# Context scores: on-chip transposes replaced by a pre-transposed DRAM copy, with the context and ctxT pools resized

A Trainium2 kernel in Tile, reviewed for correctness before it was run.

## The reference

~~~python
import numpy as np
import jax
import jax.numpy as jnp
def _softmax(x, axis=-1):
    return jax.nn.softmax(x, axis=axis)
def _gelu(x):
    return jax.nn.gelu(x, approximate=True)
def _silu(x):
    return jax.nn.silu(x)
def _sigmoid(x):
    return jax.nn.sigmoid(x)
def _layernorm(x, axis=-1, eps=1e-05):
    m = jnp.mean(x, axis=axis, keepdims=True)
    v = jnp.var(x, axis=axis, keepdims=True)
    return (x - m) / jnp.sqrt(v + eps)
def _scatter_add(tgt, idx, src, axis=0):
    return tgt.at[idx].add(src)
def _segment_sum(src, seg, n):
    return jax.ops.segment_sum(src, seg, n)
kernel_name = 'mk_perceiver_d1_seqx_r2_31ae89'
def setup_inputs(seed: int=0):
    np.random.seed(seed)
    _w = jnp.asarray
    def _rec_inputs():
        import jax
        import jax.numpy as jnp
        _rk = jax.random.key(seed)
        x = -0.0003929 + 0.9999 * jax.random.normal(jax.random.fold_in(_rk, 1), (16, 128, 512), jnp.float32)
        _lenS = 128 - jax.random.randint(jax.random.fold_in(_rk, 7), (16,), 0, max(1, 128 // 4) + 1, jnp.int32)
        _lenS2 = 2048 - jax.random.randint(jax.random.fold_in(_rk, 8), (16,), 0, max(1, 2048 // 4) + 1, jnp.int32)
        _ctx_1024P = jax.random.normal(jax.random.fold_in(_rk, 11), (16, 16, 512), jnp.float32)
        _ctx_1024c = jax.random.dirichlet(jax.random.fold_in(_rk, 511), 0.3 * jnp.ones((16,), jnp.float32), (16, 2048))
        _ctx_1024t = jnp.einsum('bsk,bkd->bsd', _ctx_1024c, _ctx_1024P)
        _ctx_1024t = _ctx_1024t * jax.lax.rsqrt(jnp.mean(jnp.square(_ctx_1024t)) + 1e-12) * 0.953939
        ctx_1024 = 4.13588e-05 + 0.999923 * (_ctx_1024t + 0.3 * jax.random.normal(jax.random.fold_in(_rk, 611), (16, 2048, 512), jnp.float32))
        return (x, ctx_1024)
    x, ctx_1024 = _rec_inputs()
    def _L0_xattn_setup():
        import jax, jax.numpy as jnp
        import numpy as np
        key = jax.random.key(seed)
        k1, k2 = jax.random.split(key)
        B, L, V, D = (8, 1024, 512, 512)
        hidden_states = jax.random.normal(k1, (B, L, D), dtype=jnp.float32)
        visual_hidden_state = jax.random.normal(k2, (B, V, D), dtype=jnp.float32)
        return {'hidden_states': hidden_states, 'visual_hidden_state': visual_hidden_state}
    _L0_xattn_all = _L0_xattn_setup()
    _L0_xattn_in = {k: v for k, v in _L0_xattn_all.items() if k in ()}
    del _L0_xattn_all
    def _L0_attn_setup():
        import jax, jax.numpy as jnp
        import numpy as np
        import math
        B, T, C = (2, 1024, 512)
        H, L = (16, 64)
        DH = C // H
        DHE = DH // 2
        THETA = 10000.0
        def _rope_cache(t, dim):
            inv_freq = 1.0 / THETA ** (jnp.arange(0, dim, 2, dtype=jnp.float32) / dim)
            freqs = jnp.arange(t, dtype=jnp.float32)[:, None] * inv_freq[None, :]
            emb = jnp.concatenate((freqs, freqs), axis=-1)
            return (jnp.cos(emb), jnp.sin(emb))
        def _apply_rope(x, cos, sin):
            x1 = x[..., 0::2]
            x2 = x[..., 1::2]
            rot = jnp.stack((-x2, x1), axis=-1).reshape(x.shape)
            return x * cos[None, None] + rot * sin[None, None]
        key = jax.random.key(seed)
        ks = jax.random.split(key, 10)
        s = 0.02
        return {'x': jax.random.normal(ks[0], (B, T, C), jnp.float32), 'Wq_down': jax.random.normal(ks[1], (C, H * L), jnp.float32) * s, 'Wk_down': jax.random.normal(ks[2], (C, H * L), jnp.float32) * s, 'Wv_down': jax.random.normal(ks[3], (C, H * L), jnp.float32) * s, 'Wq_up_c': jax.random.normal(ks[4], (L, DHE), jnp.float32) * s, 'Wq_up_e': jax.random.normal(ks[5], (L, DHE), jnp.float32) * s, 'Wk_up_c': jax.random.normal(ks[6], (L, DHE), jnp.float32) * s, 'Wk_up_e': jax.random.normal(ks[7], (L, DHE), jnp.float32) * s, 'Wv_up': jax.random.normal(ks[8], (L, DH), jnp.float32) * s, 'Wc': jax.random.normal(ks[9], (C, C), jnp.float32) * s}
    _L0_attn_all = _L0_attn_setup()
    _L0_attn_in = {k: v for k, v in _L0_attn_all.items() if k in ('Wq_down', 'Wk_down', 'Wv_down', 'Wq_up_c', 'Wq_up_e', 'Wk_up_c', 'Wk_up_e', 'Wv_up', 'Wc')}
    del _L0_attn_all
    def _L0_ffn_setup():
        import jax, jax.numpy as jnp
        import numpy as np
        B, L, H = (8, 1024, 512)
        E, K, R = (8, 2, 64)
        def _gates(cls_tok, Wr):
            logits = cls_tok @ Wr.T
            top_vals, top_idx = jax.lax.top_k(logits, K)
            neg_inf = jnp.full_like(logits, -jnp.inf)
            rows = jnp.arange(logits.shape[0])[:, None]
            masked = neg_inf.at[rows, top_idx].set(top_vals)
            return jax.nn.softmax(masked, axis=-1)
        key = jax.random.key(seed)
        k1, k2, k3, k4 = jax.random.split(key, 4)
        x = jax.random.normal(k1, (B, L, H), dtype=jnp.float32)
        Wr = jax.random.normal(k2, (E, H), dtype=jnp.float32) * (1.0 / np.sqrt(H))
        A = jax.random.normal(k3, (E, R, H), dtype=jnp.float32) * (1.0 / np.sqrt(H))
        Bw = jax.random.normal(k4, (E, H, R), dtype=jnp.float32) * (1.0 / np.sqrt(R))
        return {'x': x, 'Wr': Wr, 'A': A, 'Bw': Bw}
    _L0_ffn_all = _L0_ffn_setup()
    _L0_ffn_in = {k: v for k, v in _L0_ffn_all.items() if k in ('Wr', 'A', 'Bw')}
    del _L0_ffn_all
    return {'x': x, 'ctx_1024': ctx_1024, 'L0_attn_Wq_down': _L0_attn_in['Wq_down'], 'L0_attn_Wk_down': _L0_attn_in['Wk_down'], 'L0_attn_Wv_down': _L0_attn_in['Wv_down'], 'L0_attn_Wq_up_c': _L0_attn_in['Wq_up_c'], 'L0_attn_Wq_up_e': _L0_attn_in['Wq_up_e'], 'L0_attn_Wk_up_c': _L0_attn_in['Wk_up_c'], 'L0_attn_Wk_up_e': _L0_attn_in['Wk_up_e'], 'L0_attn_Wv_up': _L0_attn_in['Wv_up'], 'L0_attn_Wc': _L0_attn_in['Wc'], 'L0_ffn_Wr': _L0_ffn_in['Wr'], 'L0_ffn_A': _L0_ffn_in['A'], 'L0_ffn_Bw': _L0_ffn_in['Bw']}
def reference(x, ctx_1024, L0_attn_Wq_down, L0_attn_Wk_down, L0_attn_Wv_down, L0_attn_Wq_up_c, L0_attn_Wq_up_e, L0_attn_Wk_up_c, L0_attn_Wk_up_e, L0_attn_Wv_up, L0_attn_Wc, L0_ffn_Wr, L0_ffn_A, L0_ffn_Bw):
    import jax
    import jax.numpy as jnp
    def _L0_xattn_ref(hidden_states, visual_hidden_state):
        import jax, jax.numpy as jnp
        import numpy as np
        scores = jnp.einsum('bld,bvd->blv', hidden_states, visual_hidden_state)
        probs = jax.nn.softmax(scores, axis=-1)
        return jnp.einsum('blv,bvd->bld', probs, visual_hidden_state)
    def _L0_attn_ref(x, Wq_down, Wk_down, Wv_down, Wq_up_c, Wq_up_e, Wk_up_c, Wk_up_e, Wv_up, Wc):
        import jax, jax.numpy as jnp
        import numpy as np
        import math
        B, T, C = (2, 1024, 512)
        H, L = (16, 64)
        DH = C // H
        DHE = DH // 2
        THETA = 10000.0
        def _rope_cache(t, dim):
            inv_freq = 1.0 / THETA ** (jnp.arange(0, dim, 2, dtype=jnp.float32) / dim)
            freqs = jnp.arange(t, dtype=jnp.float32)[:, None] * inv_freq[None, :]
            emb = jnp.concatenate((freqs, freqs), axis=-1)
            return (jnp.cos(emb), jnp.sin(emb))
        def _apply_rope(x, cos, sin):
            x1 = x[..., 0::2]
            x2 = x[..., 1::2]
            rot = jnp.stack((-x2, x1), axis=-1).reshape(x.shape)
            return x * cos[None, None] + rot * sin[None, None]
        b, t, c = x.shape
        q_lat = (x @ Wq_down).reshape(b, t, H, L)
        k_lat = (x @ Wk_down).reshape(b, t, H, L)
        v_lat = (x @ Wv_down).reshape(b, t, H, L)
        q_c = jnp.einsum('bthl,ld->bhtd', q_lat, Wq_up_c)
        q_e = jnp.einsum('bthl,ld->bhtd', q_lat, Wq_up_e)
        k_c = jnp.einsum('bthl,ld->bhtd', k_lat, Wk_up_c)
        k_e = jnp.einsum('bthl,ld->bhtd', k_lat, Wk_up_e)
        v = jnp.einsum('bthl,ld->bhtd', v_lat, Wv_up)
        cos, sin = _rope_cache(t, DHE)
        q = jnp.concatenate([q_c, _apply_rope(q_e, cos, sin)], axis=-1)
        k = jnp.concatenate([k_c, _apply_rope(k_e, cos, sin)], axis=-1)
        scale = 1.0 / math.sqrt(DH)
        scores = jnp.einsum('bhqd,bhkd->bhqk', q, k) * scale
        causal = jnp.tril(jnp.ones((t, t), dtype=bool))
        scores = jnp.where(causal[None, None], scores, -jnp.inf)
        att = jax.nn.softmax(scores, axis=-1)
        y = jnp.einsum('bhqk,bhkd->bhqd', att, v)
        y = y.transpose(0, 2, 1, 3).reshape(b, t, c)
        return y @ Wc
    def _L0_ffn_ref(x, Wr, A, Bw):
        import jax, jax.numpy as jnp
        import numpy as np
        B, L, H = (8, 1024, 512)
        E, K, R = (8, 2, 64)
        def _gates(cls_tok, Wr):
            logits = cls_tok @ Wr.T
            top_vals, top_idx = jax.lax.top_k(logits, K)
            neg_inf = jnp.full_like(logits, -jnp.inf)
            rows = jnp.arange(logits.shape[0])[:, None]
            masked = neg_inf.at[rows, top_idx].set(top_vals)
            return jax.nn.softmax(masked, axis=-1)
        gates = _gates(x[:, 0, :], Wr)
        mid = jnp.einsum('blh,erh->belr', x, A)
        expert_out = jnp.einsum('belr,ehr->belh', mid, Bw)
        weighted = jnp.einsum('be,belh->blh', gates, expert_out)
        return x + weighted
    x = x + _L0_xattn_ref(_layernorm(x, axis=-1), ctx_1024)
    x = x + _L0_attn_ref(_layernorm(x, axis=-1), L0_attn_Wq_down, L0_attn_Wk_down, L0_attn_Wv_down, L0_attn_Wq_up_c, L0_attn_Wq_up_e, L0_attn_Wk_up_c, L0_attn_Wk_up_e, L0_attn_Wv_up, L0_attn_Wc)
    x = x + _L0_ffn_ref(_layernorm(x, axis=-1), L0_ffn_Wr, L0_ffn_A, L0_ffn_Bw)
    return x
_drawn_inputs = setup_inputs
def setup_inputs(seed=0):
    import zlib
    import numpy as np
    out = dict(_drawn_inputs(seed))
    spreads = {}
    factors = {'L0_attn_Wq_down': 8.0,
     'L0_attn_Wk_down': 8.0,
     'L0_attn_Wv_down': 8.0,
     'L0_attn_Wq_up_c': 8.0,
     'L0_attn_Wq_up_e': 8.0,
     'L0_attn_Wk_up_c': 8.0,
     'L0_attn_Wk_up_e': 8.0,
     'L0_attn_Wc': 8.0}
    for name, (base, spread) in spreads.items():
        noise = np.random.default_rng([zlib.crc32(name.encode()), seed]).standard_normal(out[name].shape)
        drawn = base * np.exp(spread * noise) if base else spread * noise
        out[name] = jnp.asarray(drawn.astype(out[name].dtype))
    for name, factor in factors.items():
        out[name] = (out[name] * factor).astype(out[name].dtype)
    return out
~~~

## The kernel before

This version passed the check below.

~~~python
import math
from contextlib import ExitStack
import numpy as np
import concourse.bass as bass
import concourse.tile as tile
from concourse import bacc, mybir
from concourse._compat import with_exitstack
from concourse.bass_utils import run_bass_kernel_spmd
F32 = mybir.dt.float32
AF = mybir.ActivationFunctionType
ALU = mybir.AluOpType
AX = mybir.AxisListType
PSUM = bass.MemoryType.PSUM
P = 128
B, S, V, D = 16, 128, 2048, 512
H, L, DH = 16, 64, 32
DE = DH // 2
E, R = 8, 64
KC = D // P
VC = V // 512
HC = H // 4
GB = 2
EPS = 1e-5
SCALE = 1.0 / math.sqrt(DH)
NEG = -1e30
C_ID, C_MASK, C_COS, C_SIN, C_BLK, C_RANK = 0, 128, 256, 272, 288, 292
C_N = 300
def constants():
    c = np.zeros((P, C_N), np.float32)
    c[:, C_ID : C_ID + P] = np.eye(P)
    c[:, C_MASK : C_MASK + P] = np.where(np.tril(np.ones((S, S), bool)), 0.0, NEG)
    inv = (1.0 / np.float32(10000.0) ** (np.arange(0, DE, 2, dtype=np.float32) / DE)).astype(np.float32)
    freqs = np.arange(S, dtype=np.float32)[:, None] * inv[None, :]
    emb = np.concatenate((freqs, freqs), axis=-1)
    c[:, C_COS : C_COS + DE] = np.cos(emb)
    c[:, C_SIN : C_SIN + DE] = np.sin(emb) * np.tile(np.array([-1.0, 1.0], np.float32), DE // 2)
    c[:, C_BLK : C_BLK + 4] = np.arange(P)[:, None] // 32 == np.arange(4)[None, :]
    c[:, C_RANK : C_RANK + E] = np.arange(E, 0, -1)
    return c
@with_exitstack
def perceiver_block(ctx: ExitStack, tc: tile.TileContext, io: dict, out: bass.AP):
    nc = tc.nc
    const = ctx.enter_context(tc.tile_pool(name="const", bufs=1))
    p1 = ctx.enter_context(tc.tile_pool(name="p1", bufs=1))
    p2 = ctx.enter_context(tc.tile_pool(name="p2", bufs=2))
    p3 = ctx.enter_context(tc.tile_pool(name="p3", bufs=3))
    p4 = ctx.enter_context(tc.tile_pool(name="p4", bufs=4))
    p6 = ctx.enter_context(tc.tile_pool(name="p6", bufs=6))
    ps_tr = ctx.enter_context(tc.tile_pool(name="ps_tr", bufs=3, space=PSUM))
    ps_sc = ctx.enter_context(tc.tile_pool(name="ps_sc", bufs=2, space=PSUM))
    ps_acc = ctx.enter_context(tc.tile_pool(name="ps_acc", bufs=3, space=PSUM))
    cst = const.tile([P, C_N], F32, name="cst")
    nc.sync.dma_start(cst, io["consts"])
    ident = cst[:, C_ID : C_ID + P]
    mhalf = const.tile([P, 1], F32, name="mhalf")
    nc.gpsimd.memset(mhalf, -0.5)
    def bank(pool, tag, name):
        return pool.tile([P, 512], F32, tag=tag, name=name)
    def layernorm(src, name):
        stats = p2.tile([P, 6], F32, tag="stats", name=f"st_{name}")
        nc.vector.bn_stats(stats, src)
        mv = p2.tile([P, 2], F32, tag="mv", name=f"mv_{name}")
        nc.vector.bn_aggr(mv, stats)
        rstd = p2.tile([P, 1], F32, tag="rstd", name=f"rs_{name}")
        nc.gpsimd.tensor_scalar_add(rstd, mv[:, 1:2], EPS)
        nc.gpsimd.tensor_tensor(rstd, rstd, mhalf, ALU.pow)
        h = p2.tile([P, D], F32, tag="h", name=f"h_{name}")
        nc.vector.tensor_scalar(h, src, mv[:, 0:1], rstd, ALU.subtract, ALU.mult)
        return h
    def transposed(src, dst, name):
        tr = bank(ps_tr, "tr", f"tr_{name}")
        for c in range(4):
            nc.tensor.transpose(tr[:, c * P : (c + 1) * P], src[:, c * P : (c + 1) * P], ident)
        nc.scalar.copy(dst, tr.rearrange("p (c t) -> p c t", c=4))
    w = {}
    def load_weights():
        for n in ("q", "k", "v"):
            w[n] = const.tile([P, KC, D], F32, name=f"w_{n}")
        w["c"] = const.tile([P, KC, D], F32, name="w_c")
        w["a"] = const.tile([P, KC, E * R], F32, name="w_a")
        w["b"] = const.tile([P, KC, D], F32, name="w_b")
        w["r"] = const.tile([P, KC, E], F32, name="w_r")
        for n in ("q", "k", "v"):
            up = const.tile([P, 2 * DH], F32, name=f"up_{n}")
            nc.vector.memset(up, 0.0)
            for j in range(2):
                rows, at = slice(j * L, (j + 1) * L), j * DH
                if n == "v":
                    nc.gpsimd.dma_start(up[rows, at : at + DH], io["Wv_up"])
                else:
                    nc.gpsimd.dma_start(up[rows, at : at + DE], io[f"W{n}_up_c"])
                    nc.gpsimd.dma_start(up[rows, at + DE : at + DH], io[f"W{n}_up_e"])
            down = []
            for g in range(2):
                pool, tag = ((p1, "att"), (p2, "sc"))[g] if n == "k" else (p6, "ctx")
                t = pool.tile([P, 4, D], F32, tag=tag, name=f"down_{n}_{g}")
                nc.gpsimd.dma_start(
                    t, io[f"W{n}_downT"][g * 512 : (g + 1) * 512].rearrange("(a p) c -> p a c", p=P)
                )
                down.append(t)
            for c in range(KC):
                ps = bank(ps_acc, "acc", f"fold_{n}_{c}")
                for pair in range(H // 2):
                    nc.tensor.matmul(
                        ps[:, pair * 2 * DH : (pair + 1) * 2 * DH],
                        down[pair // 4][:, pair % 4, c * P : (c + 1) * P],
                        up,
                        start=True,
                        stop=True,
                    )
                if c % 2:
                    nc.vector.tensor_copy(w[n][:, c, :], ps)
                else:
                    nc.scalar.copy(w[n][:, c, :], ps)
        nc.gpsimd.dma_start(w["c"], io["Wc"].rearrange("(c p) n -> p c n", p=P))
        nc.gpsimd.dma_start(w["a"], io["AT"].rearrange("(c p) n -> p c n", p=P))
        nc.gpsimd.dma_start(w["b"], io["BT"].rearrange("(c p) n -> p c n", p=P))
        nc.gpsimd.dma_start(w["r"], io["WrT"].rearrange("(c p) n -> p c n", p=P))
    state = {}
    group = {}
    waiting = []
    def front(b):
        x = p2.tile([P, D], F32, tag="x", name=f"x_{b}")
        nc.sync.dma_start(x, io["x"][b])
        cts = []
        for v in range(VC):
            ct = p6.tile([P, 4, D], F32, tag="ctx", name=f"ctx_{b}_{v}")
            nc.sync.dma_start(
                ct, io["ctx"][b, v * 512 : (v + 1) * 512].rearrange("(p j) d -> p j d", j=4)
            )
            cts.append(ct)
        h = layernorm(x, f"1_{b}")
        hT = p2.tile([P, KC, S], F32, tag="hT1", name=f"hT1_{b}")
        transposed(h, hT, f"1_{b}")
        yield
        sc = p2.tile([P, V], F32, tag="sc", name=f"sc_{b}")
        mx = p2.tile([P, VC], F32, tag="mx", name=f"mx_{b}")
        def turn(v, c):
            tr = bank(ps_tr, "tr", f"trc_{b}_{v}_{c}")
            for j in range(4):
                nc.tensor.transpose(
                    tr[:, j * P : (j + 1) * P], cts[v][:, j, c * P : (c + 1) * P], ident
                )
            t = p6.tile([P, 512], F32, tag="ctxT", name=f"ctxT_{b}_{v}_{c}")
            if c == 3:
                nc.vector.tensor_copy(t, tr)
            else:
                nc.scalar.copy(t, tr)
            return t
        order = [(v, c) for v in range(VC) for c in range(KC)]
        ahead = turn(*order[0])
        for i, (v, c) in enumerate(order):
            now = ahead
            if i + 1 < len(order):
                ahead = turn(*order[i + 1])
            if c == 0:
                ps = bank(ps_sc, "sc", f"psc_{b}_{v}")
            nc.tensor.matmul(ps, hT[:, c, :], now, start=(c == 0), stop=(c == KC - 1))
            if c == KC - 1:
                nc.vector.tensor_scalar(
                    sc[:, v * 512 : (v + 1) * 512], ps, 1.0, None, ALU.mult, ALU.max,
                    accum_out=mx[:, v : v + 1],
                )
            if c % 2:
                yield
        nm = p2.tile([P, 1], F32, tag="nm", name=f"nm_{b}")
        nc.vector.tensor_reduce(nm, mx, AX.X, ALU.max, negate=True)
        den = p2.tile([P, 1], F32, tag="den", name=f"den_{b}")
        nc.scalar.activation(sc, sc, AF.Exp, bias=nm, accum_out=den)
        rden = p2.tile([P, 1], F32, tag="rden", name=f"rden_{b}")
        nc.vector.reciprocal(rden, den)
        state[b] = (x, cts, sc, rden)
        yield
    def back(b):
        x, cts, sc, rden = state.pop(b)
        def turn(src, at, name):
            tr = bank(ps_tr, "tr", f"trp_{name}")
            for j in range(4):
                nc.tensor.transpose(
                    tr[:, j * P : (j + 1) * P], src[:, at + j * P : at + (j + 1) * P], ident
                )
            t = p3.tile([P, 4, P], F32, tag="pT", name=f"pT_{name}")
            nc.scalar.copy(t, tr.rearrange("p (j t) -> p j t", j=4))
            return t
        acc = bank(ps_acc, "acc", f"av_{b}")
        ahead = turn(sc, 0, f"{b}_0")
        for v in range(VC):
            now = ahead
            if v + 1 < VC:
                ahead = turn(sc, (v + 1) * 512, f"{b}_{v + 1}")
            for j in range(4):
                nc.tensor.matmul(
                    acc, now[:, j, :], cts[v][:, j, :],
                    start=(v == 0 and j == 0), stop=(v == VC - 1 and j == 3),
                )
            yield
        x1 = p2.tile([P, D], F32, tag="x1", name=f"x1_{b}")
        nc.vector.scalar_tensor_tensor(x1, acc, rden, x, ALU.mult, ALU.add)
        h = layernorm(x1, f"2_{b}")
        hT = p1.tile([P, KC, S], F32, tag="hT2", name=f"hT2_{b}")
        yield
        transposed(h, hT, f"2_{b}")
        qk = p1.tile([P, 2, D], F32, tag="qk", name=f"qk_{b}")
        vv = p1.tile([P, D], F32, tag="vv", name=f"vv_{b}")
        for i, n in enumerate(("q", "k", "v")):
            ps = bank(ps_acc, "acc", f"{n}_{b}")
            for c in range(KC):
                nc.tensor.matmul(ps, hT[:, c, :], w[n][:, c, :], start=(c == 0), stop=(c == KC - 1))
            nc.scalar.copy(vv if n == "v" else qk[:, i, :], ps)
            yield
        e = qk.rearrange("p i (h f) -> p (i h) f", f=DH)[:, :, DE:]
        turned = p1.tile([P, 2 * H, DE], F32, tag="turned", name=f"turned_{b}")
        for odd in range(2):
            nc.gpsimd.tensor_tensor(
                turned[:, :, odd::2],
                e[:, :, 1 - odd :: 2],
                cst[:, None, C_SIN + odd : C_SIN + DE : 2].to_broadcast([P, 2 * H, DE // 2]),
                ALU.mult,
            )
        nc.vector.tensor_tensor(
            e, e, cst[:, None, C_COS : C_COS + DE].to_broadcast([P, 2 * H, DE]), ALU.mult
        )
        nc.vector.tensor_tensor(e, e, turned, ALU.add)
        yield
        qT = p1.tile([P, HC, S], F32, tag="qT", name=f"qT_{b}")
        transposed(qk[:, 0, :], qT, f"q_{b}")
        trk = bank(ps_tr, "tr", f"trk_{b}")
        for c in range(HC):
            nc.tensor.transpose(trk[:, c * P : (c + 1) * P], qk[:, 1, c * P : (c + 1) * P], ident)
        yield
        att = p1.tile([P, H, S], F32, tag="att", name=f"att_{b}")
        for c in range(HC):
            kb = p2.tile([P, 4, S], F32, tag="kb", name=f"kb_{b}_{c}")
            nc.vector.tensor_tensor(
                kb,
                trk[:, None, c * P : (c + 1) * P].to_broadcast([P, 4, S]),
                cst[:, C_BLK : C_BLK + 4, None].to_broadcast([P, 4, S]),
                ALU.mult,
            )
            ps = bank(ps_sc, "sc", f"pss_{b}_{c}")
            nc.tensor.matmul(ps, qT[:, c, :], kb.rearrange("p h t -> p (h t)"), start=True, stop=True)
            nc.vector.tensor_tensor(
                att[:, 4 * c : 4 * c + 4, :],
                ps.rearrange("p (h t) -> p h t", h=4),
                cst[:, None, C_MASK : C_MASK + S].to_broadcast([P, 4, S]),
                ALU.add,
            )
            if c % 2:
                yield
        nmx = p2.tile([P, H], F32, tag="nmx", name=f"nmx_{b}")
        nc.vector.tensor_reduce(nmx, att, AX.X, ALU.max)
        nc.vector.tensor_scalar_mul(nmx, nmx, -SCALE)
        sm = p2.tile([P, H], F32, tag="sm", name=f"sm_{b}")
        rsm = p2.tile([P, H], F32, tag="rsm", name=f"rsm_{b}")
        for c in range(HC):
            for i in range(4 * c, 4 * c + 4):
                nc.scalar.activation(
                    att[:, i, :], att[:, i, :], AF.Exp,
                    bias=nmx[:, i : i + 1], scale=SCALE, accum_out=sm[:, i : i + 1],
                )
            hs = slice(4 * c, 4 * c + 4)
            nc.vector.reciprocal(rsm[:, hs], sm[:, hs])
            nc.vector.tensor_tensor(
                att[:, hs, :], att[:, hs, :], rsm[:, hs, None].to_broadcast([P, 4, S]), ALU.mult
            )
        yield
        flat = att.rearrange("p h t -> p (h t)")
        acc = bank(ps_acc, "acc", f"y_{b}")
        ahead = turn(flat, 0, f"a_{b}_0")
        for c in range(HC):
            now = ahead
            if c + 1 < HC:
                ahead = turn(flat, (c + 1) * 512, f"a_{b}_{c + 1}")
            for j in range(4):
                at = c * P + j * DH
                nc.tensor.matmul(
                    acc[j * DH : (j + 1) * DH, c * P : (c + 1) * P],
                    vv[:, at : at + DH], now[:, j, :], start=True, stop=True,
                )
            if c % 2:
                yield
        yT = p1.tile([P, HC, S], F32, tag="yT", name=f"yT_{b}")
        nc.scalar.copy(yT, acc.rearrange("p (c t) -> p c t", c=HC))
        acc = bank(ps_acc, "acc", f"o_{b}")
        for c in range(HC):
            nc.tensor.matmul(acc, yT[:, c, :], w["c"][:, c, :], start=(c == 0), stop=(c == HC - 1))
        x2 = p1.tile([P, D], F32, tag="x2", name=f"x2_{b}")
        nc.vector.tensor_tensor(x2, acc, x1, ALU.add)
        h = layernorm(x2, f"3_{b}")
        res = p4.tile([P, D], F32, tag="res", name=f"res_{b}")
        nc.gpsimd.tensor_tensor(res, x2, h, ALU.add)
        yield
        g = b % GB
        if g == 0:
            group["hT"] = p2.tile([P, KC, GB, S], F32, tag="hT3", name=f"hT3_{b}")
            group["res"] = []
        transposed(h, group["hT"][:, :, g, :], f"3_{b}")
        group["res"].append(res)
        yield
    def experts_in(b0):
        hT = group.pop("hT")
        lg = bank(ps_tr, "tr", f"lg_{b0}")
        for c in range(KC):
            nc.tensor.matmul(
                lg[:GB, :E], hT[:, c, :, 0], w["r"][:, c, :], start=(c == 0), stop=(c == KC - 1)
            )
        def small(n, tag):
            return p2.tile([GB, n], F32, tag=f"g_{tag}", name=f"g_{tag}_{b0}")
        rank = cst[:GB, C_RANK : C_RANK + E]
        z = small(E, "z")
        nc.vector.tensor_copy(z, lg[:GB, :E])
        top, first = [], []
        for n in range(2):
            m, key, k, one = small(1, f"m{n}"), small(E, f"key{n}"), small(1, f"k{n}"), small(E, f"one{n}")
            nc.vector.tensor_reduce(m, z, AX.X, ALU.max)
            nc.vector.scalar_tensor_tensor(key, z, m, rank, ALU.is_equal, ALU.mult)
            nc.vector.tensor_reduce(k, key, AX.X, ALU.max)
            nc.vector.tensor_scalar(one, rank, k, None, ALU.is_equal)
            top.append(m)
            first.append(one)
            if n == 0:
                rest = small(E, "rest")
                nc.vector.scalar_tensor_tensor(rest, one, -3e38, z, ALU.mult, ALU.add)
                z = rest
        nm, ex, dn = small(1, "nm"), small(1, "ex"), small(1, "dn")
        nc.vector.tensor_scalar_mul(nm, top[0], -1.0)
        nc.scalar.activation(ex, top[1], AF.Exp, bias=nm)
        nc.vector.tensor_scalar_add(dn, ex, 1.0)
        nc.vector.reciprocal(dn, dn)
        gate = small(E, "gate")
        nc.vector.scalar_tensor_tensor(gate, first[1], ex, first[0], ALU.mult, ALU.add)
        wide = p1.tile([GB, E, R], F32, tag="wide", name=f"wide_{b0}")
        nc.vector.tensor_scalar(
            wide, gate[:, :, None].to_broadcast([GB, E, R]), dn, None, ALU.mult
        )
        inner = []
        for half in range(2):
            ps = bank(ps_acc, "acc", f"mid_{b0}_{half}")
            for i in range(2):
                m = 2 * half + i
                for c in range(KC):
                    nc.tensor.matmul(
                        ps[:, i * GB * S : (i + 1) * GB * S],
                        w["a"][:, c, m * P : (m + 1) * P],
                        hT[:, c, :, :].rearrange("p g t -> p (g t)"),
                        start=(c == 0),
                        stop=(c == KC - 1),
                    )
            inner.append(ps)
        gp = bank(ps_tr, "tr", f"gp_{b0}")
        for m in range(KC):
            nc.tensor.matmul(
                gp[:, m * GB : (m + 1) * GB],
                wide.rearrange("b e r -> b (e r)")[:, m * P : (m + 1) * P],
                ident[:GB, :GB],
                start=True,
                stop=True,
            )
        gT = p2.tile([P, KC * GB], F32, tag="gT", name=f"gT_{b0}")
        nc.vector.tensor_copy(gT, gp[:, : KC * GB])
        mid = p1.tile([P, KC * GB, S], F32, tag="mid", name=f"mid_{b0}")
        for half, ps in enumerate(inner):
            at = slice(half * 2 * GB, (half + 1) * 2 * GB)
            nc.vector.tensor_tensor(
                mid[:, at, :],
                ps.rearrange("p (n t) -> p n t", t=S),
                gT[:, at, None].to_broadcast([P, 2 * GB, S]),
                ALU.mult,
            )
        waiting.append((b0, mid, group.pop("res")))
    def experts_out():
        b0, mid, res = waiting.pop()
        for g in range(GB):
            ps = bank(ps_acc, "acc", f"ffn_{b0}_{g}")
            for m in range(KC):
                nc.tensor.matmul(
                    ps, mid[:, m * GB + g, :], w["b"][:, m, :], start=(m == 0), stop=(m == KC - 1)
                )
            o = p2.tile([P, D], F32, tag="o", name=f"out_{b0}_{g}")
            nc.vector.tensor_tensor(o, ps, res[g], ALU.add)
            nc.gpsimd.dma_start(out[b0 + g], o)
    fill = (0, 0, 0, 1, 1, 0, 0, 0, 1, 1, 0, 1, 2, 0, 1, 1, 1)
    for _ in front(0):
        pass
    load_weights()
    for b in range(B):
        ahead = front(b + 1) if b + 1 < B else iter(())
        for i, _ in enumerate(back(b)):
            for _ in range(fill[i]):
                next(ahead, None)
        for _ in ahead:
            pass
        if b % GB == GB - 1:
            experts_in(b - GB + 1)
        elif waiting:
            experts_out()
    experts_out()
def kernel(**inputs):
    def laid(a):
        return np.ascontiguousarray(a)
    p = {k.removeprefix("L0_attn_").removeprefix("L0_ffn_"): np.asarray(v) for k, v in inputs.items()}
    arrays = {
        "x": laid(p["x"]),
        "ctx": laid(p["ctx_1024"]),
        "Wq_downT": laid(p["Wq_down"].T),
        "Wk_downT": laid(p["Wk_down"].T),
        "Wv_downT": laid(p["Wv_down"].T),
        "Wq_up_c": laid(p["Wq_up_c"]),
        "Wq_up_e": laid(p["Wq_up_e"]),
        "Wk_up_c": laid(p["Wk_up_c"]),
        "Wk_up_e": laid(p["Wk_up_e"]),
        "Wv_up": laid(p["Wv_up"]),
        "Wc": laid(p["Wc"]),
        "WrT": laid(p["Wr"].T),
        "AT": laid(p["A"].reshape(E * R, D).T),
        "BT": laid(p["Bw"].transpose(0, 2, 1).reshape(E * R, D)),
        "consts": constants(),
    }
    nc = bacc.Bacc("TRN2", target_bir_lowering=False, num_devices=1)
    io = {
        n: nc.dram_tensor(f"in_{n}_dram", a.shape, F32, kind="ExternalInput").ap()
        for n, a in arrays.items()
    }
    out = nc.dram_tensor("out_0_dram", (B, S, D), F32, kind="ExternalOutput").ap()
    with tile.TileContext(nc) as tc:
        perceiver_block(tc, io, out)
    r = run_bass_kernel_spmd(nc, [{f"in_{n}_dram": a for n, a in arrays.items()}], core_ids=[0])
    return r.results[0]["out_0_dram"]
~~~

## The change

The cross-attention scores need the context with its feature dimension on partitions. The previous version made that layout with TensorE transposes and PSUM evacuations. This version lays out a second copy, `ctxT`, on the host and loads it by DMA, so `front` goes straight to the score matmuls. The SBUF budget is rebalanced to suit: three 8 KiB `ctxT` tiles and five 8 KiB `ctx` tiles.

~~~diff
--- before.py
+++ after.py
@@ -44,9 +44,9 @@
     p1 = ctx.enter_context(tc.tile_pool(name="p1", bufs=1))
     p2 = ctx.enter_context(tc.tile_pool(name="p2", bufs=2))
     p3 = ctx.enter_context(tc.tile_pool(name="p3", bufs=3))
     p4 = ctx.enter_context(tc.tile_pool(name="p4", bufs=4))
-    p6 = ctx.enter_context(tc.tile_pool(name="p6", bufs=6))
+    p5 = ctx.enter_context(tc.tile_pool(name="p5", bufs=5))
     ps_tr = ctx.enter_context(tc.tile_pool(name="ps_tr", bufs=3, space=PSUM))
     ps_sc = ctx.enter_context(tc.tile_pool(name="ps_sc", bufs=2, space=PSUM))
     ps_acc = ctx.enter_context(tc.tile_pool(name="ps_acc", bufs=3, space=PSUM))
     cst = const.tile([P, C_N], F32, name="cst")
@@ -91,9 +91,9 @@
                     nc.gpsimd.dma_start(up[rows, at : at + DE], io[f"W{n}_up_c"])
                     nc.gpsimd.dma_start(up[rows, at + DE : at + DH], io[f"W{n}_up_e"])
             down = []
             for g in range(2):
-                pool, tag = ((p1, "att"), (p2, "sc"))[g] if n == "k" else (p6, "ctx")
+                pool, tag = ((p1, "att"), (p2, "sc"))[g] if n == "k" else (p5, "ctx")
                 t = pool.tile([P, 4, D], F32, tag=tag, name=f"down_{n}_{g}")
                 nc.gpsimd.dma_start(
                     t, io[f"W{n}_downT"][g * 512 : (g + 1) * 512].rearrange("(a p) c -> p a c", p=P)
                 )
@@ -121,11 +121,16 @@
     waiting = []
     def front(b):
         x = p2.tile([P, D], F32, tag="x", name=f"x_{b}")
         nc.sync.dma_start(x, io["x"][b])
+        turned_cts = []
+        for v in range(VC):
+            t = p3.tile([P, KC, 512], F32, tag="ctxT", name=f"ctxT_{b}_{v}")
+            nc.sync.dma_start(t, io["ctxT"][b, v])
+            turned_cts.append(t)
         cts = []
         for v in range(VC):
-            ct = p6.tile([P, 4, D], F32, tag="ctx", name=f"ctx_{b}_{v}")
+            ct = p5.tile([P, 4, D], F32, tag="ctx", name=f"ctx_{b}_{v}")
             nc.sync.dma_start(
                 ct, io["ctx"][b, v * 512 : (v + 1) * 512].rearrange("(p j) d -> p j d", j=4)
             )
             cts.append(ct)
@@ -134,36 +139,21 @@
         transposed(h, hT, f"1_{b}")
         yield
         sc = p2.tile([P, V], F32, tag="sc", name=f"sc_{b}")
         mx = p2.tile([P, VC], F32, tag="mx", name=f"mx_{b}")
-        def turn(v, c):
-            tr = bank(ps_tr, "tr", f"trc_{b}_{v}_{c}")
-            for j in range(4):
-                nc.tensor.transpose(
-                    tr[:, j * P : (j + 1) * P], cts[v][:, j, c * P : (c + 1) * P], ident
-                )
-            t = p6.tile([P, 512], F32, tag="ctxT", name=f"ctxT_{b}_{v}_{c}")
-            if c == 3:
-                nc.vector.tensor_copy(t, tr)
-            else:
-                nc.scalar.copy(t, tr)
-            return t
-        order = [(v, c) for v in range(VC) for c in range(KC)]
-        ahead = turn(*order[0])
-        for i, (v, c) in enumerate(order):
-            now = ahead
-            if i + 1 < len(order):
-                ahead = turn(*order[i + 1])
-            if c == 0:
-                ps = bank(ps_sc, "sc", f"psc_{b}_{v}")
-            nc.tensor.matmul(ps, hT[:, c, :], now, start=(c == 0), stop=(c == KC - 1))
-            if c == KC - 1:
-                nc.vector.tensor_scalar(
-                    sc[:, v * 512 : (v + 1) * 512], ps, 1.0, None, ALU.mult, ALU.max,
-                    accum_out=mx[:, v : v + 1],
-                )
-            if c % 2:
-                yield
+        for v in range(VC):
+            ps = bank(ps_sc, "sc", f"psc_{b}_{v}")
+            for c in range(KC):
+                nc.tensor.matmul(
+                    ps, hT[:, c, :], turned_cts[v][:, c, :], start=(c == 0), stop=(c == KC - 1)
+                )
+                if c % 2 and c < KC - 1:
+                    yield
+            nc.vector.tensor_scalar(
+                sc[:, v * 512 : (v + 1) * 512], ps, 1.0, None, ALU.mult, ALU.max,
+                accum_out=mx[:, v : v + 1],
+            )
+            yield
         nm = p2.tile([P, 1], F32, tag="nm", name=f"nm_{b}")
         nc.vector.tensor_reduce(nm, mx, AX.X, ALU.max, negate=True)
         den = p2.tile([P, 1], F32, tag="den", name=f"den_{b}")
         nc.scalar.activation(sc, sc, AF.Exp, bias=nm, accum_out=den)
@@ -401,8 +391,11 @@
     p = {k.removeprefix("L0_attn_").removeprefix("L0_ffn_"): np.asarray(v) for k, v in inputs.items()}
     arrays = {
         "x": laid(p["x"]),
         "ctx": laid(p["ctx_1024"]),
+        "ctxT": laid(
+            p["ctx_1024"].reshape(B, VC, P, 4, KC, P).transpose(0, 1, 5, 4, 3, 2)
+        ).reshape(B, VC, P, KC, 512),
         "Wq_downT": laid(p["Wq_down"].T),
         "Wk_downT": laid(p["Wk_down"].T),
         "Wv_downT": laid(p["Wv_down"].T),
         "Wq_up_c": laid(p["Wq_up_c"]),
~~~

## The check

The check is the build for the chip, then a run in the instruction-level simulator with its race detector on. The run must end, and the outputs must be finite and agree with the reference within bounds. The ways it can end:

A. it passes
B. a data race: two accesses to the same memory (SBUF, PSUM or DRAM) that nothing orders, a PSUM bank conflict among them
C. a semaphore race: a wait that different increments can meet, or an increment or clear that is not ordered with a wait and can change what the wait sees
D. deadlock or hang: instructions wait on each other for ever, whether the build finds the cycle, the simulator stops, or the run times out
E. NaN or inf turns up in an output or on the way
F. wrong values: finite, but they differ from the reference by more than the check allows
G. a read of memory that was never written or still holds another tile's data, or an access out of bounds
H. the build refuses the kernel: no space, an operand or instruction that the hardware rules do not allow, or a check of the builder such as low-precision accumulation
I. the chip stops the program with an error

## The review, before the run

**Host layout: safe.** The `ctx` load puts row `v*512 + 4p + j` at `ct[p, j, :]`. The old transpose therefore gave `t[dd, j*128+p] = ctx[v*512+4p+j, c*128+dd]`. The new `reshape(B, VC, P, 4, KC, P).transpose(0, 1, 5, 4, 3, 2)` is indexed (b, v, dd, c, j, p), and flattening j, p to 512 gives the same element. Score columns keep the order that the AV matmuls expect. Tile and DRAM slice are both `[128, 4, 512]`.

**Yields: safe.** Each v yields after c = 1 and again after the `tensor_scalar`, so there are still eight, and `fill` keeps its meaning.

**PSUM: safe on capacity.** Banks are 3 + 2 + 3 = 8. Each score group fills one bank, with `start` at c = 0 and `stop` at c = 3.

**Races: none found.** Every SBUF and PSUM tile is Tile-managed and the DRAM inputs are only read.

**SBUF space: tight.** Bytes per partition, rounding each tile to 32:
- const 51296
- p1 30720
- p2 2 × 25472 = 50944
- p3 3 × (2048 + 8192) = 30720
- p4 8192
- p5 40960

The sum is 212832. Trainium skill's SBUF page gives about 208 KiB usable, so next to nothing is spare. It appears to fit, with some risk from small hidden allocations.

**The `ctxT` ring: safe.** There are three slots for four tiles per batch. `ctxT_b_3` waits for the v = 0 score matmuls, which need only `hT` and a `ps_sc` bank.

**The `ctx` ring: the place that deserves the least trust.** `load_weights()` borrows this tag: `else (p5, "ctx")` covers the two `down` tiles of q and later those of v. It runs after `front(0)` has been drained and before `back(0)`.

The tag's first writes come in this order: `ctx_0_0`..`ctx_0_3`, `down_q_0`, `down_q_1`, `down_v_0`, `down_v_1`. The four batch-0 tiles are now read only by the AV matmuls in `back(0)`, `acc, now[:, j, :], cts[v][:, j, :]`, so they stay live through the weight folding.

With six slots, four context tiles and both q tiles fitted. The q pair was freed after its folds, and the v pair reused those slots. With five, `down_q_0` takes the last slot and `down_q_1` needs a `ctx_0_*` tile to be released.

The scheduler could help only by hoisting the AV matmuls of batch 0 above the folds, since their scores, softmax and `ps_tr` transposes do not depend on the weights. Their output, however, is `acc = bank(ps_acc, "acc", f"av_{b}")`, and every fold uses the same tag: `ps = bank(ps_acc, "acc", f"fold_{n}_{c}")`. Tiles of one tag are first written in code order, so `av_0` comes after all twelve fold tiles.

Each fold bank needs both halves (`down[pair // 4]`, pairs 0–3 and 4–7). `fold_q_0`, `fold_q_1` and `fold_q_2` can each start from `down_q_0` and occupy all three `acc` banks. None can finish, so `fold_q_3` gets no bank.

The cycle is:
- `down_q_1` needs a `ctx` slot.
- The slot needs AV of batch 0 to release `ctx_0_0`.
- AV needs an `acc` bank behind the q folds.
- The q folds need `down_q_1`.

`down_q_0` cannot be released either, because `fold_q_3` still has to read it. No engine reordering breaks this cycle, and slot assignment during the build should report it.

In steady state five slots would suffice: `ctx_{b+1}_0` takes the spare and the rest follow AV of batch b. Only the weight-loading phase needs six.

**Numerics and uninitialised reads: safe.** The score matmuls consume the same values in the same order, and each `ctxT` and `ctx` DMA fills its whole tile.

Chances: A 3%, B 1%, C 1%, D 88%, E 0.5%, F 1%, G 0.5%, H 5%, I 0%.

Forecast: D

## The result

The version deadlocked.

~~~text
DeadlockException: Deadlock detected!
Tile down_q_1_167 (needed by I-168, InstDMACopy from kernel.py::97) is waiting for a slot of tag 'ctx' of pool 'p5' (bufs=5); all of that tag's slots are held by ctx_0_0_96, ctx_0_1_98, ctx_0_2_100, ctx_0_3_102, down_q_0_165.
Tile fold_q_3_199 (needed by I-200, InstMatmult from kernel.py::104) is waiting for a slot of tag 'acc' of pool 'ps_acc' (bufs=3); all of that tag's slots are held by fold_q_0_169, fold_q_1_179, fold_q_2_189.
Tile pT_0_3_346 (needed by I-347, InstTensorCopy from kernel.py::173) is waiting for a slot of tag 'pT' of pool 'p3' (bufs=3); all of that tag's slots are held by pT_0_0_317, pT_0_1_324, pT_0_2_335.
Tile x_2_644 (needed by I-645, InstDMACopy from kernel.py::124) is waiting for a slot of tag 'x' of pool 'p2' (bufs=2); all of that tag's slots are held by x_0_86, x_1_356.
Tile ctxT_2_1_648 (needed by I-649, InstDMACopy from kernel.py::128) is waiting for a slot of tag 'ctxT' of pool 'p3' (bufs=3); all of that tag's slots are held by ctxT_1_2_362, ctxT_1_3_364, ctxT_2_0_646.
If the tiles on a line above must be live at the same time, raise bufs= for their tag or give some of them another tag.
  line 418, in kernel: with tile.TileContext(nc) as tc:
~~~

## The repair

A later version passed the same check. Against the failing version:

~~~diff
--- before.py
+++ after.py
@@ -92,7 +92,7 @@
                     nc.gpsimd.dma_start(up[rows, at + DE : at + DH], io[f"W{n}_up_e"])
             down = []
             for g in range(2):
-                pool, tag = ((p1, "att"), (p2, "sc"))[g] if n == "k" else (p5, "ctx")
+                pool, tag = ((p1, "att"), (p2, "sc"))[g] if n == "k" else (p3, "ctxT")
                 t = pool.tile([P, 4, D], F32, tag=tag, name=f"down_{n}_{g}")
                 nc.gpsimd.dma_start(
                     t, io[f"W{n}_downT"][g * 512 : (g + 1) * 512].rearrange("(a p) c -> p a c", p=P)
~~~

## Why

The fault is the smaller pool, `p5 = ctx.enter_context(tc.tile_pool(name="p5", bufs=5))`, together with the line in `load_weights` that still borrows its tag: `else (p5, "ctx")`.

In code order the tag's first writes are:
- four context tiles in `front(0)`;
- then, in `load_weights()`, `down_q_0` and `down_q_1`, followed by the two `down_v` tiles.

The first five tiles fill the five slots. The tool lists exactly these as holders: `ctx_0_0_96, ctx_0_1_98, ctx_0_2_100, ctx_0_3_102, down_q_0_165`. The waiter is `down_q_1_167`, which comes after all of them in code order.

None of the five can be released.

**The context tiles.** After the change their only readers are the AV matmuls in `back(0)`, `acc, now[:, j, :], cts[v][:, j, :]`. Those stand later in the code than `down_q_1`. Hoisting them would help, but they write `av_0`, a tile of tag `acc` in `ps_acc`. The fold tiles use that tag and come earlier in code, so `av_0` cannot get a bank before them.

**`down_q_0`.** Each fold bank reads pairs 0–3 from it and pairs 4–7 from `down_q_1` (`down[pair // 4]`). `fold_q_0`, `fold_q_1` and `fold_q_2` hold the three banks and cannot finish. `fold_q_3` must still read `down_q_0` but has no bank. This is the tool's second line.

So `down_q_1` waits for a slot, the slot waits for AV or for `fold_q_3`, and both of those wait for banks that only `down_q_1` can free.

The other three lines are consequences:
- `pT_0_3` waits for `pT_0_0`, whose readers are AV matmuls. The score transposes and three of their copies in `back(0)` were scheduled ahead of the blocked folds, but the matmuls could not be.
- `x_2` waits for `x_0`, last read by `nc.vector.scalar_tensor_tensor(x1, acc, rden, x, ALU.mult, ALU.add)`, after AV of batch 0.
- `ctxT_2_1` waits for `ctxT_1_2`. `fill` gives `front(1)` four steps before the `pss_0_*` tiles, so the third score group of batch 1 comes after them in `ps_sc`. They need the folded weights.

The previous version had six slots, enough for four context tiles and the q pair.

The repair is one line: the q and v `down` tiles move to `(p3, "ctxT")`. Both tile shapes take 8 KiB per partition, so no pool grows. The `ctxT_0_*` tiles are last read by the score matmuls of `front(0)`, which precede `load_weights()` and need no weight. All three slots can therefore drain. The q pair then fits with one slot left for `down_v_0`, and `down_v_1` follows once the q folds are done. The `ctx` tag now holds only context tiles.

This is a cure: `down_q_1` no longer waits for a reader that comes later in the code, and the repaired version passed the whole check. The host layout, the DMA loads of the context and the score loop are unchanged by it.

The evidence does not settle what the borrowed slots cost in time, or whether a fourth `acc` bank would also have broken the cycle (not run).

## On a chip

The build stops with `DeadlockException`, so no program reaches a chip. By the code the cycle is real and not a checker's formality: a program issued in this order would wait for ever, and the Trainium skill's page "Debugging Trainium Hangs" names an unsatisfiable set of waits as a cause of kernel hangs.

## The review in hindsight

The review was right in both letter and cause. The deciding step was to ask who still uses the borrowed tag and when its earlier tiles die: "they stay live through the weight folding", followed by "`down_q_1` needs a `ctx_0_*` tile to be released".

It then tested the one escape, hoisting AV above the folds, and closed it with the order of the `acc` tag. It also closed the second escape, the release of `down_q_0`, by counting three banks against four q folds. The tool's first two lines match that count name for name.

It did not foresee the `pT`, `x` and `ctxT` lines, but those are consequences of the same cycle. Its space sum of 212832 bytes was tight, and the repaired version, with pools of the same size, passed.

## What to carry to other kernels

When `bufs` of a tag is lowered, list every place that borrows the tag, setup code included, and count the live tiles there as well as in the steady loop. For each tile that must wait for a slot, find the last reader of every holder. If that reader comes later in the code, check whether it can run early, including whether its own output tile queues behind the waiter's consumers in another tag. Scratch is safer in a tag whose earlier tiles have all had their last read before that point in the code.
